# A change to a kernel

A Trainium2 kernel in raw Bass. Each change is traced through the code before it is run; then its result is given, and at the end why.

## The kernel

This version passes the check below. Parts that the changes do not touch are left out, as marked.

~~~python
from contextlib import ExitStack, contextmanager
import concourse.bass as bass
from concourse import mybir
P = 128
ALU = mybir.AluOpType
ACT = mybir.ActivationFunctionType
F32 = mybir.dt.float32
I32 = mybir.dt.int32
AX_X = mybir.AxisListType.X
WIN = 64
LAG = 2
CAPACITY_FACTOR = 1.25
# ... lines 13 to 15 left out
LN_TILES = 7
LN_BUFS = 4
MOST_FINS = 6
C_IDENT, C_TRI, C_IOTA, C_HALVES, C_ODD, C_RANK, C_SEG = 0, 128, 256, 320, 384, 448, 456
def segments_of(tiles):
    if tiles >= 90:
        last = [25, 25, 23]
        return [tiles - sum(last)] + last
    return [tiles - tiles // 2, tiles // 2]
def capacity_of(tokens, experts):
    return max(1, -int(-CAPACITY_FACTOR * tokens // experts))
def layout_of(n, e, experts):
    tiles = -(-n // P)
    edge_tiles = -(-e // P)
# ... lines 30 to 35 stand in the diff
    for c in caps:
# ... lines 37 to 43 stand in the diff
def paces_of(products, iterations):
    for pattern in ([2, 3, 3], [3, 3, 3], [4, 4, 3], [4, 4, 4]):
        paces = [2] + [pattern[j % 3] for j in range(iterations - 1)]
        if sum(paces) >= products:
            return paces
    return paces
def steps_of(tiles, seg, ffn, per_step):
    steps = [dict(agg=0), dict(agg=1)]
    node = f = k0 = place = 0
    last = len(seg) - 1
    ends = [seg[0], sum(seg[:last]), tiles]
    products, paces = [], [0] * tiles
    def plan_products(s):
        end = k0 + ffn[s] - EXTRA
        for k in range(k0, end):
            first = [("turn", k)] if k == k0 else []
            ahead = k + 2 < end
            products.append(first + [("layer1", k)] + [("rows", k + 2), ("weights1", k + 2)] * ahead)
            products.append([("turn", k + 1)] * (k + 1 < end) + [("layer2", k)] + [("weights2", k + 2)] * ahead)
    def take(it, n, s):
        n = min(n, len(products))
        if n:
            it["ops"] = [(max(0, i - n + 3) if n > 1 else 0, kind, k, buffer_of(s, last))
                         for i in range(n) for kind, k in products[i]]
            del products[:n]
    def fins(it, ready):
# ... lines 70 to 101 left out
    steps.append(dict(rank=tiles - 1, plan=last, slots=last))
    fins(steps[-1], ends[1])
    steps.append(dict(sched=last))
# ... lines 105 to 115 left out
    before = None
# ... lines 117 to 122 left out
MOVING = ("agg", "node", "rank", "fin", "done")
# ... lines 124 to 159 left out
def gnn_moe_kernel(nc, x, src_t, dst_t, w_t, w_gnn, b_gnn, gate_w, gate_b, w1, b1, w2, b2, consts, limits,
                   zeros, out, sizes):
    N, D = x.shape
    E8 = gate_w.shape[2]
    F = b1.shape[1] * b1.shape[2]
    FC = F // P
    KD = D // P
    HALF = FC // 2
# ... lines 168 to 173 stand in the diff
    NC, FINS = sizes["aggregate"], sizes["fins"]
    LATE_FINS = 2 * FINS
    WINDOWS = NC // WIN
    S = len(SEG)
    KTOT = sum(FFN)
    ROWS = BASE[-1]
    STEPS = steps_of(NT, SEG, FFN, FINS)
    TIMELINE = timeline_of(STEPS, NT)
    LN_ROWS = P * LN_TILES
    LN_FULL = N // LN_ROWS
    assert D == 2 * P and E8 == 8 and min(SEG) >= 7 and max(FFN) <= 48 and LAST_ROWS > 0
    ln_dram = nc.dram_tensor("normed", (N, D), F32).ap()
    x2_dram = nc.dram_tensor("x_after_gnn", (N, D), F32).ap()
    hbuf = nc.dram_tensor("rows_by_expert", (ROWS, D), F32).ap()
    KBUF = [0, FFN[0], sum(FFN[:-1]), KTOT]
    ybuf = [nc.dram_tensor(f"expert_outputs{g}", (max(KBUF[g + 1] - KBUF[g], 1) * P, D), F32).ap() for g in range(3)]
    with ExitStack() as ctx:
        def sb(name, shape, dt=F32):
            return ctx.enter_context(nc.sbuf_tensor(name, shape, dt))
        def psum(name, shape):
            return ctx.enter_context(nc.psum_tensor(name, shape, F32))
        def sem(name):
            return ctx.enter_context(nc.semaphore(name))
        aggT = sb("aggT", [P, KD, NC])
# ... lines 198 to 205 stand in the diff
        cst = sb("cst", [P, C_SEG + E8 * S])
        ones = sb("ones", [P, P])
        eps = sb("eps", [P, 1])
        wg_sb = sb("wg_sb", [P, KD, D])
# ... lines 210 to 215 stand in the diff
        hTs = sb("hTs", [P, KD, P])
        st6 = sb("st6", [P, 6])
        mv = sb("mv", [P, 2])
# ... lines 219 to 222 left out
        slot_i = sb("slot_i", [P, 1], I32)
        slots = sb("slots", [P, NT])
        chosen = sb("chosen", [P, NT])
        gain = sb("gain", [P, NT])
        seen = sb("seen", [P, E8])
        offs = sb("offs", [P, E8])
        WSZ = KD * F + FC * D + FC + D
        wsl = sb("wsl", [P, 2, WSZ])
        hin = sb("hin", [P, 2, D])
        hTf = sb("hTf", [P, KD, P])
        hmid = sb("hmid", [P, FC, P])
        yrow = sb("yrow", [P, 2, D])
# ... lines 235 to 241 stand in the diff
        finite = sb("finite", [P, NT])
        flag_i = sb("flag_i", [1, 2], I32)
        flag_bc = sb("flag_bc", [P, 1])
        ps_agg = psum("ps_agg", [P, 2, 512])
# ... lines 246 to 250 left out
        ident = cst[:, C_IDENT:C_IDENT + P]
        tri = cst[:, C_TRI:C_TRI + P]
        iota = cst[:, C_IOTA:C_IOTA + WIN]
        halves = cst[:, C_HALVES:C_HALVES + WIN]
        oddity = cst[:, C_ODD:C_ODD + WIN]
        rank8 = cst[:, C_RANK:C_RANK + E8]
        def w1_at(b):
            return wsl[:, b, 0:KD * F].rearrange("p (k f) -> p k f", k=KD)
        def w2_at(b):
            return wsl[:, b, KD * F:KD * F + FC * D].rearrange("p (c d) -> p c d", c=FC)
        def b1_at(b):
            return wsl[:, b, KD * F + FC * D:KD * F + FC * D + FC]
# ... lines 263 to 265 left out
        def ln_buf(u):
            return ln_space[:, u * LN_TILES * D:(u + 1) * LN_TILES * D].rearrange("p (t d) -> p t d", d=D)
        agg_flat = aggT[:, :, :].rearrange("p k c -> p (k c)")
        def yg_at(place):
# ... lines 270 to 280 stand in the diff
        s_memset = sem("s_memset")
        s_lnx = [sem(f"s_lnx{u}") for u in range(LN_BUFS)]
        s_lnmv = sem("s_lnmv")
        s_lnsd = sem("s_lnsd")
        s_lnrs = sem("s_lnrs")
        s_lny = sem("s_lny")
        s_lnst = [sem(f"s_lnst{u}") for u in range(LN_BUFS)]
# ... lines 288 to 292 left out
        s_flag = sem("s_flag")
        g_idx, g_msg, g_onehot, g_mm, g_dve = (sem(q) for q in ("g_idx", "g_msg", "g_onehot", "g_mm", "g_dve"))
        s_idx = [sem(f"s_idx{q}") for q in range(3)]
# ... lines 296 to 303 stand in the diff
            sem(q) for q in ("s_tr", "s_hTs", "s_log", "s_ls", "s_exp", "s_choice", "s_rank", "s_route", "s_scat"))
        s_slink, s_slotlink, s_ends, s_plan, s_pad, s_dummy = (
            sem(q) for q in ("s_slink", "s_slotlink", "s_ends", "s_plan", "s_pad", "s_dummy"))
# ... lines 307 to 318 left out
        def finite_col(f, r):
            return finite[0:r, bass.ds(f, 1)]
        def known(value):
            return isinstance(value, int)
        def later(value):
            return not (known(value) and value == 0)
        def hold(eng, name, semaphore, value):
            eng.wait_ge(semaphore, value)
            if not known(value):
                eng.sem_inc(s_held[name], 1)
        class Links:
            def __init__(self, eng, name, semaphore, start):
                self.eng, self.name, self.semaphore, self.start, self.n = eng, name, semaphore, start, 0
            def mark(self, instruction):
                instruction.then_inc(self.semaphore, 1)
                self.n += 1
            def wait(self):
                hold(self.eng, self.name, self.semaphore, self.start + self.n)
            def __call__(self, instruction):
                self.mark(instruction)
                self.wait()
# ... lines 340 to 346 left out
        def walk(eng, steps, sched=None, extra=None):
            used = {kind: [0] * LATE_FINS for kind in ("fin", "done")}
            for count, body, strides in TIMELINE:
# ... lines 350 to 361 left out
                with iterations(eng, count) as t:
                    here = {kind: list(of) for kind, of in used.items()}
                    for it in body:
                        at = {x: it[x] + t * strides.get(x, 0) if x in it else None for x in MOVING}
# ... lines 366 to 404 left out
        def half(k, b):
# ... lines 406 to 412 left out
        LN_TOTAL = LN_FULL + (N > LN_FULL * LN_ROWS)
# ... lines 414 to 434 left out
        def _(sp):
            sp.dma_start(dst_i, dst_t).then_inc(s_dst, 16)
            def load(b, u, again):
                if again is not None:
                    hold(sp, "sp", s_lnst[u], again)
                sp.dma_start(ln_buf(u), x[bass.ds(b * LN_ROWS, LN_ROWS), :].rearrange(
                    "(p t) d -> p t d", t=LN_TILES)).then_inc(s_lnx[u], 16)
# ... lines 442 to 464 left out
            if left % P:
                sp.dma_start(ln_buf(u)[0:left % P, left // P, :], x[N - left % P:N, :]).then_inc(s_lnx[u], 16)
# ... lines 467 to 475 left out
            def rows(k, b):
                first = sp.snap(sp.value_load(plan[0:1, bass.ds(k * 4 + 1, 1)], min_val=0, max_val=ROWS - P))
                if not (known(k) and k < 2):
                    hold(sp, "sp", s_ft, k - 1)
                sp.dma_start(hin[:, b, :], hbuf[bass.ds(first, P), :]).then_inc(s_hin[b], 16)
# ... lines 481 to 505 left out
            def load_x(n):
# ... lines 507 to 510 left out
                sp.dma_start(xt[0:r, :], x[bass.ds(n * P, r), :]).then_inc(s_xt, 16)
            def steps(a, n, m, ops, fins, done, it):
# ... lines 513 to 515 left out
                if n is not None:
                    r = rows_of(n)
                    hold(sp, "sp", s_x2, n + 1)
                    sp.dma_start(x2_dram[bass.ds(n * P, r), :], xt[0:r, :]).then_inc(s_x2st, 16)
                if fins and not later(fins[0][0]):
                    sp.wait_ge(s_x2st, 16 * NT)
                    sp.wait_ge(s_aggS, NT)
                for f, place, used in fins:
# ... lines 524 to 526 left out
                    sp.dma_start(xg_at(place)[0:r, :], x2_dram[bass.ds(f * P, r), :]).then_inc(s_xg[place], 16)
                experts_work(ops(1))
                experts_work(ops(2))
            def sched(s):
# ... lines 531 to 535 left out
                for e in range(E8):
                    row = sp.value_load(pads[0:1, s * E8 + e:s * E8 + e + 1], min_val=0, max_val=ROWS - P)
                    sp.dma_start(hbuf[bass.ds(row, P), :], zeros).then_inc(s_pad, 16)
# ... lines 539 to 549 left out
            def extra(s):
# ... lines 551 to 554 left out
                def skip():
                    for k, b in extra_tiles(s):
                        for signal, size in ((s_hin, 16), (s_w1, 32), (s_w2, 32)):
                            sp.wait_ge(signal[b], size * half(k, b))
# ... lines 559 to 564 left out
            with sp.If(redo >= 1):
                def again(f, r):
                    if later(f):
                        hold(sp, "sp", r_out, f * 16)
                    sp.dma_start(xg_at(1)[0:r, :], x2_dram[bass.ds(f * P, r), :]).then_inc(r_in, 16)
                    hold(sp, "sp", r_dve, f * LINKS_REDO + LINKS_REDO)
                    sp.dma_start(out[bass.ds(f * P, r), :], xg_at(1)[0:r, :]).then_inc(r_out, 16)
                each_row_tile(sp, again)
                sp.wait_ge(r_out, 16 * NT)
# ... lines 574 to 576 left out
        def _(pool):
            pool.memset(aggT[:, :, :], 0.0).then_inc(s_zero, 1)
# ... lines 579 to 603 left out
            def steps(a, n, m, ops, fins, done, it):
# ... lines 605 to 611 left out
                if fins and not later(fins[0][0]):
                    pool.wait_ge(s_aggS, NT)
# ... lines 614 to 650 left out
        def _(act):
# ... lines 652 to 656 left out
            def normalize(b, u, tiles):
                small = ln_small[:, u, 0:tiles, :]
                hold(act, "act", s_lnrs, b + 1)
                for t in range(tiles):
                    r = ln_rows(b, t)
                    last = nc.scalar.activation(ln_buf(u)[0:r, t, :], ln_buf(u)[0:r, t, :], ACT.Identity,
                                                bias=small[0:r, t, 9:10], scale=small[0:r, t, 8:9])
                last.then_inc(s_lny, 1)
# ... lines 665 to 673 left out
                else:
                    act.dma_start(ln_dram[bass.ds(b * LN_ROWS, LN_ROWS), :].rearrange(
                        "(p t) d -> p t d", t=LN_TILES), ln_buf(u)).then_inc(s_lnst[u], 16)
            ln_batches(act, deviation, normalize)
            def relu(k, b):
                hold(act, "act", s_w1[b], half(k, b) * 32 + 32)
                for c in range(FC):
                    if c % HALF == 0:
                        hold(act, "act", s_l1, k * 2 + c // HALF + 1)
                    ins = nc.scalar.activation(hmid[:, c, :], ps_h[:, c, :], ACT.Relu, bias=b1_at(b)[:, c:c + 1])
                    if c % HALF == HALF - 1:
                        ins.then_inc(s_relu, 1)
            def experts_work(ops, between=()):
                between = list(between)
                for kind, k, b, to in ops:
# ... lines 689 to 692 left out
                    elif kind == "layer2":
                        row = act.snap(act.value_load(plan[0:1, bass.ds(k * 4 + 2, 1)], min_val=0,
                                                      max_val=(KBUF[to + 1] - KBUF[to] - 1) * P))
                        hold(act, "act", s_y, k + 1)
                        act.dma_start(ybuf[to][bass.ds(row, P), :], yrow[:, b, :]).then_inc(s_yst[b], 16)
                check(between)
            def check(tiles):
                for f, place, used in tiles:
                    r = rows_of(f)
                    hold(act, "act", s_fin, f + 1)
                    nc.scalar.activation(junk[0:r, :], xg_at(place)[0:r, :], ACT.Copy, scale=0.0,
# ... lines 704 to 711 stand in the diff
                    hold(act, "act", s_added[2], min(n + LAG, NG) if known(n) else n + LAG)
                    if later(n):
                        hold(act, "act", s_n1, n)
                    nc.scalar.copy(aggS[:, :, :], aggT[:, :, bass.ds(n * P, P)]).then_inc(s_aggS, 1)
                if m is not None:
# ... lines 717 to 727 stand in the diff
                        hold(act, "act", s_log, n)
                    nc.scalar.copy(hTs[:, :, :], ps_tr[:, 0:D].rearrange("p (k t) -> p k t", k=KD)
                                   ).then_inc(s_hTs, 1)
                experts_work(ops(2))
            def extra(s):
                def skip():
                    act.wait_ge(s_relu, 2 * extra_tiles(s)[0][0])
                    act.sem_inc(s_relu, 2 * EXTRA)
                    for k, b in extra_tiles(s):
                        act.wait_ge(s_yst[b], 16 * half(k, b))
                        act.sem_inc(s_yst[b], 16)
                to = buffer_of(s, S - 1)
                if_needed(act, s, lambda k, b: experts_work([("layer1", k, b, to), ("layer2", k, b, to)]), skip)
            walk(act, steps, extra=extra)
        @block.tensor
# ... lines 743 to 750 stand in the diff
            pe.wait_ge(s_pre, 2)
            nc.tensor.transpose(ps_tr[0:1, 0:P], chk[:, 0:1], ident).then_inc(s_prepe, 1)
            pe.wait_ge(s_pre, 3)
            nc.tensor.matmul(ps_tr[:, P:P + 1], ones[0:1, :], chk[0:1, 2:3], start=True, stop=True
                             ).then_inc(s_prepe, 1)
            pe.wait_ge(s_flag, 1)
            fast = pe.value_load(flag_i[0:1, 0:1], min_val=0, max_val=1)
            with pe.If(fast < 1):
                with pe.Fori(0, NG) as g:
                    hold(pe, "pe", g_msg, g * (16 * G) + 16 * G)
                    with pe.Fori(0, WINDOWS) as w:
                        hold(pe, "pe", g_onehot, g * WINDOWS + w + 1)
                        for k in range(KD):
                            for j in range(G):
                                last = nc.tensor.matmul(ps_agg[:, 0, k * WIN:(k + 1) * WIN],
                                                        msg[:, j, k * P:(k + 1) * P], onehot[:, j, :],
                                                        start=j == 0, stop=j == G - 1)
                        last.then_inc(g_mm, 1)
            with pe.Else():
                pe.sem_inc(s_held["pe"], 1)
            def sub(a, q):
                hold(pe, "pe", s_msg[q], a * (16 * SUBS[q]) + 16 * SUBS[q])
                hold(pe, "pe", s_onehot[q], a + 1)
                if q == 2:
# ... lines 775 to 786 stand in the diff
                    hold(pe, "pe", s_x2, n)
                for k in range(KD):
                    last = nc.tensor.matmul(ps_x2[:, 0:D], aggS[:, k, :], wg_sb[:, k, :],
                                            start=k == 0, stop=k == KD - 1)
                last.then_inc(s_n1, 1)
            def turn_node(n):
                hold(pe, "pe", s_h, n + 1)
                if later(n):
                    hold(pe, "pe", s_route, n)
                for k in range(KD):
                    last = nc.tensor.transpose(ps_tr[:, k * P:(k + 1) * P], hrow[:, k * P:(k + 1) * P], ident)
                last.then_inc(s_tr, 1)
            def logits(n):
                hold(pe, "pe", s_hTs, n + 1)
                for k in range(KD):
                    last = nc.tensor.matmul(ps_tr[:, D:D + E8], hTs[:, k, :], gw_sb[:, k, :],
                                            start=k == 0, stop=k == KD - 1)
                last.then_inc(s_log, 1)
# ... lines 805 to 811 left out
            def turn_ffn(k, b):
# ... lines 813 to 815 left out
                for q in range(KD):
                    last = nc.tensor.transpose(ps_in[:, q * P:(q + 1) * P], hin[:, b, q * P:(q + 1) * P], ident)
                last.then_inc(s_ft, 1)
            def layer1(k, b):
                hold(pe, "pe", s_hTf, k + 1)
                hold(pe, "pe", s_w1[b], half(k, b) * 32 + 32)
                for c in range(FC):
                    for q in range(KD):
                        last = nc.tensor.matmul(ps_h[:, c, :], w1_at(b)[:, q, c * P:(c + 1) * P], hTf[:, q, :],
                                                start=q == 0, stop=q == KD - 1)
                    if c % HALF == HALF - 1:
                        last.then_inc(s_l1, 1)
            def layer2(k, b):
                hold(pe, "pe", s_w2[b], half(k, b) * 32 + 32)
                if later(k):
                    hold(pe, "pe", s_y, k)
                for c in range(FC):
                    if c % HALF == 0:
                        hold(pe, "pe", s_relu, k * 2 + c // HALF + 1)
                    last = nc.tensor.matmul(ps_y[:, 0:D], hmid[:, c, :], w2_at(b)[:, c, :],
                                            start=c == 0, stop=c == FC - 1)
                last.then_inc(s_l2, 1)
# ... lines 838 to 841 left out
            def steps(a, n, m, ops, fins, done, it):
                if a is not None:
                    sub(a, 0)
# ... lines 845 to 860 stand in the diff
                def work(k, b):
                    turn_ffn(k, b)
                    layer1(k, b)
# ... lines 864 to 872 left out
            nc.tensor.transpose(ps_tr[0:1, 0:P], fix[:, 0:1], ident).then_inc(s_redope, 1)
        @block.vector
        def _(dve):
# ... lines 876 to 878 left out
            def moments(b, u, tiles):
                small = ln_small[:, u, 0:tiles, :]
                hold(dve, "dve", s_lnx[u], ln_stores(u) if known(b) and b == LN_FULL
                     else b // LN_BUFS * 16 + 16 if known(b) else (b - u) * (16 // LN_BUFS) + 16)
                for t in range(tiles):
                    r = ln_rows(b, t)
                    last = dve.bn_stats(small[0:r, t, 0:6], ln_buf(u)[0:r, t, :])
                last.then_inc(s_lnc, 1)
                hold(dve, "dve", s_lnc, b + 1)
                for t in range(tiles):
                    r = ln_rows(b, t)
                    last = dve.bn_aggr(small[0:r, t, 6:8], small[0:r, t, 0:6])
                last.then_inc(s_lnmv, 1)
            def scales(b, u, tiles):
                link = Links(dve, "dve", s_lnl, b * 2)
                small = ln_small[:, u, 0:tiles, :]
# ... lines 895 to 899 left out
            dve.memset(ln_small[:, :, :, :], 0.0).then_inc(s_memset, 1)
            dve.wait_ge(s_memset, 3)
            link = Links(dve, "dve", sem("s_prelink"), 0)
            dve.wait_ge(s_dst, 16)
# ... lines 904 to 919 stand in the diff
            def scales_and_next(b, u, tiles):
                scales(b, u, tiles)
                if known(b):
                    if b < LN_TOTAL - 1:
                        moments(b + 1, (u + 1) % LN_BUFS, ln_tiles(b + 1))
                else:
                    moments(b + 1, (u + 1) % LN_BUFS, LN_TILES)
# ... lines 927 to 936 stand in the diff
            dve.sem_inc(s_pre, 1)
            dve.wait_ge(s_prepe, 2)
            link(dve.tensor_reduce(chk[0:1, 1:2], ps_tr[0:1, 0:P], AX_X, ALU.min))
            link(dve.tensor_scalar(chk[0:1, 2:3], chk[0:1, 1:2], 0.0, None, ALU.is_ge))
            dve.sem_inc(s_pre, 1)
            link.mark(dve.tensor_copy(flag_i[0:1, 0:1], chk[0:1, 2:3]))
            dve.wait_ge(s_prepe, 3)
            link.mark(dve.tensor_copy(flag_bc[:, :], ps_tr[:, P:P + 1]))
            link.mark(dve.memset(seen[:, :], 0.0))
            link.mark(dve.memset(hrow[:, :], 0.0))
            link.mark(dve.memset(xt[:, :], 0.0))
            link.mark(dve.tensor_copy(offs[:, :], cst[:, C_SEG:C_SEG + E8]))
            link.mark(dve.memset(finite[:, :], 0.0))
# ... lines 950 to 969 stand in the diff
                        wlink(dve.tensor_tensor(
                            onehot[:, :, :], onehot[:, :, :],
                            fix[:, 32:32 + G].unsqueeze(2).to_broadcast([P, G, WIN]), ALU.mult))
                        dve.sem_inc(g_onehot, 1)
                        hold(dve, "dve", g_mm, g * WINDOWS + w + 1)
                        columns = aggT[:, :, bass.ds(w * WIN, WIN)]
                        wlink(dve.tensor_tensor(
                            columns, columns, ps_agg[:, 0, 0:KD * WIN].rearrange("p (k c) -> p k c", k=KD), ALU.add))
                        wlink(dve.tensor_scalar(at, at, -float(WIN), None, ALU.add))
# ... lines 979 to 982 left out
            def prep(a, q):
                n = SUBS[q]
                col = a * G + OFF[q]
                dve.tensor_copy(idx[:, OFF[q]:OFF[q] + n], src_sb[:, bass.ds(col, n)]).then_inc(s_idx[q], 1)
                hot = onehot[:, OFF[q]:OFF[q] + n, :]
                dve.tensor_tensor(hot, iota.unsqueeze(1).to_broadcast([P, n, WIN]),
                                  rel[:, bass.ds(col, n)].unsqueeze(2).to_broadcast([P, n, WIN]), ALU.is_equal
                                  ).then_inc(s_eq, 1)
                hold(dve, "dve", s_eq, a * 3 + q + 1)
# ... lines 992 to 1005 stand in the diff
                link(dve.tensor_tensor(xt[:, :], xt[:, :], bg_sb[:, :], ALU.add))
            def norm_a(n, link):
                hold(dve, "dve", s_n1, n + 1)
                link.mark(dve.tensor_tensor(xt[:, :], xt[:, :], ps_x2[:, 0:D], ALU.add))
# ... lines 1010 to 1014 left out
            def norm_b(n, link):
                hold(dve, "dve", s_sd, n + 1)
                link(dve.reciprocal(rs[:, :], sd[:, :]))
                if later(n):
                    hold(dve, "dve", s_scat, n * 16)
                dve.tensor_scalar(hrow[:, :], xt[:, :], mv[:, 0:1], rs[:, 0:1], ALU.subtract, ALU.mult
# ... lines 1021 to 1023 left out
            def route_a(n, link):
                hold(dve, "dve", s_log, n + 1)
                link(dve.tensor_tensor(cols8(0), ps_tr[:, D:D + E8], gb_sb[:, :], ALU.add))
                link(dve.tensor_reduce(sc[:, 0:1], cols8(0), AX_X, ALU.max))
                link.mark(dve.tensor_scalar(cols8(1), cols8(0), sc[:, 0:1], None, ALU.subtract))
# ... lines 1029 to 1051 left out
            def copy_in(k, b):
# ... lines 1053 to 1055 left out
                dve.tensor_copy(hTf[:, :, :], ps_in[:, 0:D].rearrange("p (k t) -> p k t", k=KD)).then_inc(s_hTf, 1)
            def expert_out(k, b):
# ... lines 1058 to 1061 left out
                dve.tensor_tensor(yrow[:, b, :], ps_y[:, 0:D], b2_at(b), ALU.add).then_inc(s_y, 1)
            def final_index(f, place, used):
                if later(used):
                    hold(dve, "dve", s_yg[place], used * 16)
                dve.tensor_copy(yidx[:, place:place + 1], slots[:, bass.ds(f, 1)]).then_inc(s_yidx, 1)
            def final(f, place, used):
# ... lines 1068 to 1070 left out
                dve.scalar_tensor_tensor(out=xg_at(place)[0:r, :], in0=yg_at(place)[0:r, :],
                                         scalar=gain[0:r, bass.ds(f, 1)], in1=xg_at(place)[0:r, :],
                                         op0=ALU.mult, op1=ALU.add).then_inc(s_fin, 1)
            def experts_work(ops):
                for kind, k, b, to in ops:
                    if kind == "turn":
                        copy_in(k, b)
                    elif kind == "layer2":
                        expert_out(k, b)
            def steps(a, n, m, ops, fins, done, it):
                link = Links(dve, "dve", s_nlink, n * LINKS_NODE) if n is not None else None
                pieces = planning(it["plan"]) if "plan" in it else iter(())
                for fin in fins:
                    final_index(*fin)
# ... lines 1085 to 1112 stand in the diff
            def planning(s):
                T, K, k0 = SEG[s], FFN[s], sum(FFN[:s])
                link = Links(dve, "dve", s_slink, s * LINKS_PLAN)
# ... lines 1116 to 1118 left out
                ek, stk, at, odd = (fix2[:, 48 + j * 48:48 + j * 48 + K] for j in range(4))
                segrow = cst[:, C_SEG + s * E8:C_SEG + (s + 1) * E8]
                dve.wait_ge(s_route, sum(SEG[:s + 1]))
                link(dve.tensor_tensor(rows, seen[:, :], offs[:, :], ALU.add))
                link(dve.tensor_copy(pads[0:1, s * E8:(s + 1) * E8], rows[0:1, :]))
                dve.sem_inc(s_ends, 1)
                link(dve.tensor_tensor(n8, rows, segrow, ALU.subtract))
                link(dve.tensor_scalar(n8, n8, 1.0 / P, None, ALU.mult))
                cmp = fix[:, 0:E8 * (T + 1)].rearrange("p (e q) -> p e q", e=E8)
                link(dve.tensor_tensor(cmp, io[:, 0:T + 1].unsqueeze(1).to_broadcast([P, E8, T + 1]),
                                       n8.unsqueeze(2).to_broadcast([P, E8, T + 1]), ALU.is_lt))
                link(dve.tensor_reduce(nt, cmp, AX_X, ALU.add))
                link(dve.tensor_copy(cum, nt))
                for e in range(1, E8):
                    link(dve.tensor_tensor(cum[:, e:e + 1], cum[:, e:e + 1], cum[:, e - 1:e], ALU.add))
                yield
                half_tiles = fix[:, 0:WIN]
# ... lines 1136 to 1170 left out
            def point_to_outputs(s):
# ... lines 1172 to 1179 left out
                part, step = slots[:, n0:n0 + T], fix2[:, 48:48 + T]
# ... lines 1181 to 1199 left out
            dve.wait_ge(s_checked, NT)
# ... lines 1201 to 1210 left out
            with dve.If(redo >= 1):
                def again(f, r):
# ... lines 1213 to 1215 left out
                    dve.tensor_copy(yidx[:, 0:1], slots[:, bass.ds(f, 1)]).then_inc(r_idx, 1)
# ... lines 1217 to 1228 left out
def kernel(**inputs):
    import numpy as np
    import concourse.bacc as bacc
    from concourse.bass_utils import run_bass_kernel_spmd
    x = np.ascontiguousarray(inputs["x"])
    N, D = x.shape
# ... lines 1235 to 1237 left out
    z = layout_of(N, edges, experts)
    NT, COLS, S = z["tiles"], z["columns"], len(z["seg"])
    def by_tile(a, fill):
        a = np.asarray(a)
        whole = np.full(COLS * P, fill, a.dtype)
        whole[:edges] = a
        return np.ascontiguousarray(whole.reshape(COLS, P).T)
    consts = np.zeros((P, C_SEG + experts * S), np.float32)
    consts[:, C_IDENT:C_IDENT + P] = np.eye(P)
    consts[:, C_TRI:C_TRI + P] = np.triu(np.ones((P, P)), 1)
    consts[:, C_IOTA:C_IOTA + WIN] = np.arange(WIN)
    consts[:, C_HALVES:C_HALVES + WIN] = np.arange(WIN) // 2
    consts[:, C_ODD:C_ODD + WIN] = np.arange(WIN) % 2
# ... lines 1251 to 1257 stand in the diff
        return np.ascontiguousarray(np.moveaxis(a.reshape(*lead, r // P, P, c), -3, -2))
    arrays = dict(
        x=x, src_t=by_tile(inputs["src"], 0), dst_t=by_tile(inputs["dst"], N - 1),
        w_t=by_tile(inputs["edge_weight"], 0),
        w_gnn=rows(np.asarray(inputs["L0_gnn_W"]).T, P), b_gnn=np.asarray(inputs["L0_gnn_b"]).reshape(1, D),
        gate_w=rows(inputs["L0_ffn_gate_w"], P), gate_b=np.asarray(inputs["L0_ffn_gate_b"]),
        w1=rows(inputs["L0_ffn_w1"], P),
        b1=np.ascontiguousarray(np.asarray(inputs["L0_ffn_b1"]).reshape(experts, F // P, P).transpose(0, 2, 1)),
        w2=rows(inputs["L0_ffn_w2"], P),
        b2=np.ascontiguousarray(np.broadcast_to(np.asarray(inputs["L0_ffn_b2"])[:, None, :], (experts, P, D))),
        consts=consts, limits=np.ascontiguousarray(limits), zeros=np.zeros((P, D), np.float32),
# ... lines 1269 to 1272 left out
    out = nc.dram_tensor("out_x", (N, D), F32, kind="ExternalOutput").ap()
# ... lines 1274 to 1276 left out
~~~

## The check

Each version is built for the chip and then run in the instruction-level simulator with its race detector on. The run must end, and the outputs must be finite and agree with the reference within bounds. A version can fail by a data race, a semaphore race, a deadlock, NaN or inf, wrong values, a read of memory that it has not written, or a refusal by the build. The simulator fills memory that was never written with NaN and refuses most reads of bytes that still belong to an earlier tile.

## Change 1, to the kernel above

~~~diff
--- before.py
+++ after.py
@@ -30,6 +30,7 @@
     group = -(-edge_tiles // tiles)
     third = -(-group // 3)
     subs = [third, third, group - 2 * third]
+    halves = [[-(-n // 2), n // 2] for n in subs]
     seg = segments_of(tiles)
     caps = [P * (t + 1) for t in seg]
     base = [0]
@@ -37,7 +38,7 @@
         base.append(base[-1] + (experts + 1) * c)
     columns = -(-(n + WIN) // WIN) * WIN
     fins = min(MOST_FINS, columns // (4 * P))
-    return dict(tiles=tiles, aggregate=columns, fins=fins, group=group, subs=subs, seg=seg, caps=caps, base=base,
+    return dict(tiles=tiles, aggregate=columns, fins=fins, group=group, subs=subs, halves=halves, seg=seg, caps=caps, base=base,
                 columns=(tiles + 1) * group, ffn=[t + experts - 1 for t in seg])
 def buffer_of(s, last):
     return 2 if s == last else min(s, 1)
@@ -168,6 +169,10 @@
     NT, G, SUBS, SEG, CAPS, BASE, COLS, FFN = (sizes[q] for q in (
         "tiles", "group", "subs", "seg", "caps", "base", "columns", "ffn"))
     OFF = [0, SUBS[0], SUBS[0] + SUBS[1]]
+    HALVES = sizes["halves"]
+    BASES = 2 * len(SUBS)
+    HALF_OFF = [OFF[q] + h * HALVES[q][0] for q in range(3) for h in range(2)]
+    HALF_LEN = [HALVES[q][h] for q in range(3) for h in range(2)]
     NG = NT
     LAST_ROWS = N - (NT - 1) * P
     CAP = capacity_of(N, E8)
@@ -198,8 +203,8 @@
         src_sb = sb("src_sb", [P, COLS], I32)
         rel = sb("rel", [P, COLS])
         wgt = sb("wgt", [P, COLS])
-        base_bc = sb("base_bc", [P, 3 * (NG + 1)])
-        base_i = sb("base_i", [1, 3 * (NG + 1)], I32)
+        base_bc = sb("base_bc", [P, BASES * (NG + 1)])
+        base_i = sb("base_i", [1, BASES * (NG + 1)], I32)
         msg = sb("msg", [P, G, D])
         onehot = sb("onehot", [P, G, WIN])
         idx = sb("idx", [P, G], I32)
@@ -210,6 +215,7 @@
         bg_sb = sb("bg_sb", [P, D])
         gw_sb = sb("gw_sb", [P, KD, E8])
         gb_sb = sb("gb_sb", [P, E8])
+        pairs = sb("pairs", [P, 2, D])
         aggS = sb("aggS", [P, KD, P])
         xt = sb("xt", [P, D])
         hrow = sb("hrow", [P, D])
@@ -235,7 +241,7 @@
         plan = sb("plan", [1, 4 * KTOT], I32)
         pads = sb("pads", [1, E8 * S], I32)
         more_i = sb("more_i", [1, S], I32)
-        junk = sb("junk", [P, D])
+        junk = pairs[:, 0, :]
         fix = sb("fix", [P, 2 * D])
         fix2 = sb("fix2", [P, D])
         yidx = sb("yidx", [P, LATE_FINS], I32)
@@ -270,11 +276,11 @@
             return agg_flat[:, place * D:(place + 1) * D]
         def xg_at(place):
             return agg_flat[:, (LATE_FINS + place) * D:(LATE_FINS + place + 1) * D]
-        ln_small = sb("ln_small", [P, LN_BUFS, LN_TILES, 10])
+        ln_small = fix[:, 0:LN_BUFS * LN_TILES * 10].rearrange("p (u t c) -> p u t c", u=LN_BUFS, t=LN_TILES)
         msg_flat = msg[:, :, :].rearrange("p g d -> p (g d)")
         dst_i = msg_flat[:, 0:COLS].bitcast(I32)
-        lim_sb = msg_flat[:, COLS:COLS + 3 * (NG + 1)]
-        chk = msg_flat[:, COLS + 3 * (NG + 1):COLS + 6 * (NG + 1) + 8]
+        lim_sb = msg_flat[:, COLS:COLS + BASES * (NG + 1)]
+        chk = msg_flat[:, COLS + BASES * (NG + 1):COLS + 2 * BASES * (NG + 1) + 8]
         s_const = sem("s_const")
         s_dst = sem("s_dst")
         s_edges = sem("s_edges")
@@ -296,8 +302,10 @@
         s_onehot = [sem(f"s_onehot{q}") for q in range(3)]
         s_msg = [sem(f"s_msg{q}") for q in range(3)]
         s_mm = [sem(f"s_mm{q}") for q in range(3)]
+        s_pair, s_turned = sem("s_pair"), sem("s_turned")
         s_added = [sem(f"s_added{q}") for q in range(3)]
         s_eq = sem("s_eq")
+        s_half = sem("s_half")
         s_aggS, s_n1, s_xt, s_x2, s_x2st = (sem(q) for q in ("s_aggS", "s_n1", "s_xt", "s_x2", "s_x2st"))
         s_nlink, s_mv, s_sd, s_h = (sem(q) for q in ("s_nlink", "s_mv", "s_sd", "s_h"))
         s_tr, s_hTs, s_log, s_ls, s_exp, s_choice, s_rank, s_route, s_scat = (
@@ -704,8 +712,15 @@
                                          accum_out=finite_col(f, r)).then_inc(s_checked, 1)
                     hold(act, "act", s_checked, f + 1)
                     act.dma_start(out[bass.ds(f * P, r), :], xg_at(place)[0:r, :]).then_inc(s_out[place], 16)
+            def pair_out(a, q):
+                hold(act, "act", s_mm[q], a * 2 + 2)
+                if q == 2:
+                    hold(act, "act", s_turned, a * 3 + 1)
+                elif later(a):
+                    hold(act, "act", s_turned, a * 3 + q - 1)
+                nc.scalar.copy(pairs[:, q % 2, :], ps_agg[:, q % 2, 0:D]).then_inc(s_pair, 1)
             def steps(a, n, m, ops, fins, done, it):
-                if n is None and m is None:
+                if n is None and m is None and a is None:
                     experts_work(ops(0) + ops(1) + ops(2), done)
                     return
                 if n is not None:
@@ -717,11 +732,17 @@
                     hold(act, "act", s_ls, m + 1)
                     nc.scalar.activation(rt[:, 2 * E8:3 * E8], rt[:, E8:2 * E8], ACT.Exp,
                                          accum_out=sc[:, 1:2]).then_inc(s_exp, 1)
+                if a is not None:
+                    pair_out(a, 0)
                 experts_work(ops(0))
                 if n is not None:
                     hold(act, "act", s_mv, n + 1)
                     nc.scalar.activation(sd[:, :], mv[:, 1:2], ACT.Sqrt, bias=eps[:, 0:1]).then_inc(s_sd, 1)
+                if a is not None:
+                    pair_out(a, 1)
                 experts_work(ops(1))
+                if a is not None:
+                    pair_out(a, 2)
                 if n is not None:
                     hold(act, "act", s_tr, n + 1)
                     if later(n):
@@ -743,8 +764,8 @@
         def _(pe):
             pe.wait_ge(s_memset, 2)
             pe.wait_ge(s_pre, 1)
-            for q in range(3):
-                firsts = rel[0:1, OFF[q]:OFF[q] + NG * G + 1:G]
+            for q in range(BASES):
+                firsts = rel[0:1, HALF_OFF[q]:HALF_OFF[q] + NG * G + 1:G]
                 last = nc.tensor.matmul(ps_h[:, q, 0:NG + 1], ones[0:1, :], firsts, start=True, stop=True)
             last.then_inc(s_prepe, 1)
             pe.wait_ge(s_const, 80)
@@ -775,12 +796,21 @@
                     hold(pe, "pe", s_added[0], a + 1)
                 elif later(a):
                     hold(pe, "pe", s_added[2 - q], a)
+                for i in range(HALVES[q][0]):
+                    for h in range(2):
+                        if i < HALVES[q][h]:
+                            j = HALF_OFF[2 * q + h] + i
+                            ins = nc.tensor.matmul(ps_agg[h * WIN:(h + 1) * WIN, q % 2, 0:D],
+                                                   onehot[:, j, :], msg[:, j, :],
+                                                   start=i == 0, stop=i == HALVES[q][h] - 1)
+                            if i == HALVES[q][h] - 1:
+                                ins.then_inc(s_mm[q], 1)
+            def turn_pair(a, q):
+                hold(pe, "pe", s_pair, a * 3 + q + 1)
                 for k in range(KD):
-                    for j in range(OFF[q], OFF[q] + SUBS[q]):
-                        last = nc.tensor.matmul(ps_agg[:, q % 2, k * WIN:(k + 1) * WIN],
-                                                msg[:, j, k * P:(k + 1) * P], onehot[:, j, :],
-                                                start=j == OFF[q], stop=j == OFF[q] + SUBS[q] - 1)
-                last.then_inc(s_mm[q], 1)
+                    last = nc.tensor.transpose(ps_agg[:, q % 2, D + k * P:D + (k + 1) * P],
+                                               pairs[:, q % 2, k * P:(k + 1) * P], ident)
+                last.then_inc(s_turned, 1)
             def gnn(n):
                 hold(pe, "pe", s_aggS, n + 1)
                 if later(n):
@@ -845,16 +875,21 @@
                 if m is not None:
                     ranks(m)
                 experts_work(ops(0))
+                if a is not None:
+                    turn_pair(a, 0)
                 if n is not None:
                     gnn(n)
                 if a is not None:
                     sub(a, 1)
                 experts_work(ops(1))
                 if a is not None:
+                    turn_pair(a, 1)
                     sub(a, 2)
                 if n is not None:
                     turn_node(n)
                 experts_work(ops(2))
+                if a is not None:
+                    turn_pair(a, 2)
                 if n is not None:
                     logits(n)
             def extra(s):
@@ -904,16 +939,16 @@
             link(dve.tensor_copy(rel[:, :], dst_i))
             dve.sem_inc(s_pre, 1)
             dve.wait_ge(s_prepe, 1)
-            firsts = base_bc[:, :].rearrange("p (g q) -> p g q", q=3)
-            for q in range(3):
+            firsts = base_bc[:, :].rearrange("p (g q) -> p g q", q=BASES)
+            for q in range(BASES):
                 link.mark(dve.tensor_copy(firsts[:, :, q], ps_h[:, q, 0:NG + 1]))
             link.wait()
             link.mark(dve.tensor_copy(base_i[0:1, :], base_bc[0:1, :]))
             rel3 = rel[:, :].rearrange("p (g j) -> p g j", j=G)
-            for q in range(3):
-                part = rel3[:, :, OFF[q]:OFF[q] + SUBS[q]]
-                link.mark(dve.tensor_tensor(part, part, firsts[:, :, q:q + 1].to_broadcast([P, NG + 1, SUBS[q]]),
-                                            ALU.subtract))
+            for q in range(BASES):
+                part = rel3[:, :, HALF_OFF[q]:HALF_OFF[q] + HALF_LEN[q]]
+                link.mark(dve.tensor_tensor(part, part, firsts[:, :, q:q + 1].to_broadcast(
+                    [P, NG + 1, HALF_LEN[q]]), ALU.subtract))
             def first_moments(b, u, tiles):
                 if known(b) and b == 0:
                     moments(b, u, tiles)
@@ -927,10 +962,10 @@
             ln_batches(dve, first_moments, scales_and_next)
             dve.wait_ge(s_const, 80)
             dve.wait_ge(s_edges, 48)
-            link(dve.tensor_tensor(chk[:, 8:8 + 3 * (NG + 1)], base_bc[:, :], lim_sb, ALU.subtract))
+            link(dve.tensor_tensor(chk[:, 8:8 + BASES * (NG + 1)], base_bc[:, :], lim_sb, ALU.subtract))
             link.mark(dve.tensor_reduce(chk[:, 3:4], rel[:, :], AX_X, ALU.min))
             link.mark(dve.tensor_reduce(chk[:, 4:5], rel[:, :], AX_X, ALU.max))
-            link(dve.tensor_reduce(chk[:, 5:6], chk[:, 8:8 + 3 * (NG + 1)], AX_X, ALU.min))
+            link(dve.tensor_reduce(chk[:, 5:6], chk[:, 8:8 + BASES * (NG + 1)], AX_X, ALU.min))
             link(dve.tensor_scalar(chk[:, 4:5], chk[:, 4:5], -1.0, float(WIN - 1), ALU.mult, ALU.add))
             link(dve.tensor_tensor(chk[:, 3:4], chk[:, 3:4], chk[:, 4:5], ALU.min))
             link(dve.tensor_tensor(chk[:, 0:1], chk[:, 3:4], chk[:, 5:6], ALU.min))
@@ -950,20 +985,22 @@
             link.wait()
             dve.sem_inc(s_flag, 1)
             dve.wait_ge(s_zero, 1)
+            dve.wait_ge(s_lny, LN_TOTAL)
             fast = dve.value_load(flag_i[0:1, 0:1], min_val=0, max_val=1)
             with dve.If(fast < 1):
                 at = fix[:, 0:G]
                 with dve.Fori(0, NG) as g:
-                    glink = Links(dve, "dve", g_dve, g * (5 + 4 * WINDOWS))
+                    glink = Links(dve, "dve", g_dve, g * (2 + BASES + 4 * WINDOWS))
                     glink(dve.tensor_copy(idx[:, :], src_sb[:, bass.ds(g * G, G)]))
                     dve.sem_inc(g_idx, 1)
-                    for q in range(3):
+                    for q in range(BASES):
+                        at_q = at[:, HALF_OFF[q]:HALF_OFF[q] + HALF_LEN[q]]
                         glink.mark(dve.tensor_tensor(
-                            at[:, OFF[q]:OFF[q] + SUBS[q]], rel[:, bass.ds(g * G + OFF[q], SUBS[q])],
-                            base_bc[:, bass.ds(g * 3 + q, 1)].to_broadcast([P, SUBS[q]]), ALU.add))
+                            at_q, rel[:, bass.ds(g * G + HALF_OFF[q], HALF_LEN[q])],
+                            base_bc[:, bass.ds(g * BASES + q, 1)].to_broadcast([P, HALF_LEN[q]]), ALU.add))
                     glink(dve.tensor_copy(fix[:, 32:32 + G], wgt[:, bass.ds(g * G, G)]))
                     with dve.Fori(0, WINDOWS) as w:
-                        wlink = Links(dve, "dve", g_dve, g * (5 + 4 * WINDOWS) + w * 4 + 5)
+                        wlink = Links(dve, "dve", g_dve, g * (2 + BASES + 4 * WINDOWS) + w * 4 + 2 + BASES)
                         wlink(dve.tensor_tensor(
                             onehot[:, :, :], iota.unsqueeze(1).to_broadcast([P, G, WIN]),
                             at.unsqueeze(2).to_broadcast([P, G, WIN]), ALU.is_equal))
@@ -992,14 +1029,21 @@
                 dve.tensor_tensor(hot, hot, wgt[:, bass.ds(col, n)].unsqueeze(2).to_broadcast([P, n, WIN]),
                                   ALU.mult).then_inc(s_onehot[q], 1)
             def sub(a, q):
-                first = dve.snap(dve.value_load(base_i[0:1, bass.ds(a * 3 + q, 1)], min_val=0, max_val=N - 1))
-                hold(dve, "dve", s_mm[q], a + 1)
-                prev, val = (2, a) if q == 0 else (q - 1, a + 1)
-                if not (known(a) and a == 0 and q == 0):
-                    hold(dve, "dve", s_added[prev], val)
-                columns = aggT[:, :, bass.ds(first, WIN)]
-                dve.tensor_tensor(columns, columns, ps_agg[:, q % 2, 0:KD * WIN].rearrange("p (k c) -> p k c", k=KD), ALU.add
-                                  ).then_inc(s_added[q], 1)
+                for h in range(2):
+                    first = dve.snap(dve.value_load(base_i[0:1, bass.ds(a * BASES + 2 * q + h, 1)],
+                                                    min_val=0, max_val=N - 1))
+                    if h == 0:
+                        hold(dve, "dve", s_turned, a * 3 + q + 1)
+                        prev, val = (2, a) if q == 0 else (q - 1, a + 1)
+                        if not (known(a) and a == 0 and q == 0):
+                            hold(dve, "dve", s_added[prev], val)
+                    else:
+                        hold(dve, "dve", s_half, a * 3 + q + 1)
+                    columns = aggT[:, :, bass.ds(first, WIN)]
+                    half = ps_agg[:, q % 2, D:2 * D].rearrange("p (k c) -> p k c", k=KD)[:, :, h * WIN:(h + 1) * WIN]
+                    dve.tensor_tensor(columns, columns, half, ALU.add).then_inc(s_added[q] if h else s_half, 1)
+            def next_prep(a, q):
+                hold(dve, "dve", s_mm[q], a * 2 + 2)
                 prep(a + 1, q)
             def bias(n, link):
                 hold(dve, "dve", s_xt, n * 16 + 16)
@@ -1085,28 +1129,34 @@
                 for tile in done:
                     final(*tile)
                 if a is not None:
-                    sub(a, 0)
+                    next_prep(a, 0)
                 if m is not None:
                     route_b(m, Links(dve, "dve", s_nlink, m * LINKS_NODE + LINKS_NODE - LINKS_RANK))
                 if n is not None:
                     bias(n, link)
                 next(pieces, None)
                 experts_work(ops(0))
+                if a is not None:
+                    sub(a, 0)
                 if n is not None:
                     norm_a(n, link)
                 if a is not None:
-                    sub(a, 1)
+                    next_prep(a, 1)
                 next(pieces, None)
                 experts_work(ops(1))
+                if a is not None:
+                    sub(a, 1)
                 if n is not None:
                     norm_b(n, link)
                 if a is not None:
-                    sub(a, 2)
+                    next_prep(a, 2)
                 for _ in pieces:
                     pass
                 if "slots" in it:
                     point_to_outputs(it["slots"])
                 experts_work(ops(2))
+                if a is not None:
+                    sub(a, 2)
                 if n is not None:
                     route_a(n, link)
                     assert link.n == LINKS_NODE - LINKS_RANK, link.n
@@ -1251,7 +1301,8 @@
     consts[:, C_RANK:C_RANK + experts] = experts - np.arange(experts)
     for s in range(S):
         consts[:, C_SEG + s * experts:C_SEG + (s + 1) * experts] = z["base"][s] + z["caps"][s] * np.arange(experts)
-    limits = np.broadcast_to(np.repeat(P * (np.arange(NT + 1) - 1), 3).astype(np.float32), (P, 3 * (NT + 1)))
+    bases = 2 * len(z["subs"])
+    limits = np.broadcast_to(np.repeat(P * (np.arange(NT + 1) - 1), bases).astype(np.float32), (P, bases * (NT + 1)))
     def rows(a, chunk):
         a = np.asarray(a)
         *lead, r, c = a.shape
~~~

### Trace

1. Hunks in diff order.
- layout: `halves` splits each of the three sub-groups in two.
- `HALVES`, `BASES` = 6, `HALF_OFF`, `HALF_LEN` are added.
- `base_bc` and `base_i` grow to 6·(NG+1) columns.
- New SBUF `pairs` [P,2,D]; `junk` becomes `pairs[:, 0, :]`.
- `ln_small` becomes a view of `fix[:, 0:280]`.
- `lim_sb` and `chk` widen inside `msg_flat`, and `chk` starts later.
- New semaphores `s_pair`, `s_turned`, `s_half`.
- ACT: `pair_out`, and a changed early return.
- PE: six preamble matmuls into `ps_h`, new `sub`, `turn_pair`, a new step order.
- DVE: preamble over six bases, a wait on `s_lny`, slow-path counts, `sub` in two adds, `next_prep`, a new step order.
- Host: `limits` widened.

2. Indices. With sub-group sizes [6,6,4], for example, halves are [3,3],[3,3],[2,2] and `HALF_OFF` is 0,3,6,9,12,14. The last `firsts` column is HALF_OFF + NG·G, below COLS = (NG+1)·G. An odd size such as 5 gives [3,2], covered by `if i < HALVES[q][h]`. A sub-group of one tile would give a zero half and only one `s_mm` increment; the problem size is not printed, so this stays a small risk. `chk` has 6(NG+1)+8 columns and the slice `8:8 + BASES * (NG + 1)` ends at its edge.

3. Does `ps_h[:, q, 0:NG + 1]` reach q = 5 legally? It needs FC ≥ 6. The allocation is left out. `ps_h[:, c, :]` runs over FC, and the `HALF` split with a semaphore increment per half fits FC = 8 over two banks. Each of the six matmuls is a complete one-instruction group, so a bank bit clear by a later one costs nothing.

4. New matmul: stationary `onehot[:, j, :]` is 128×64 and moving `msg[:, j, :]` is 128×256, so the output is 64×256 at partition 0 or 64. The two halves are open together in one bank: h0 start, h1 start, h0, h1 and so on. Does h1's start clear h0's bits? The Trainium skill's PSUM page limits the clear to the bank on the 32-partition quadrants written, and says groups in different quadrants of one bank are independent. Quadrants 0-1 and 2-3 are disjoint. Both use all 128 rows, so they differ by column tile, which that page allows in one bank. Closed.

5. Layout arithmetic. `pairs` row h·64+c holds window column c of half h. The transpose of feature chunk k lands at `D + k * P`, giving features on partitions and h·64+c on columns. DVE takes `[:, :, h * WIN:(h + 1) * WIN]` of the two chunks. This matches `aggT[:, :, first:first+WIN]`. Columns 0:256 plus 256:512 exactly fill the 2 KiB bank. The add has one PSUM input and one SBUF input, which is legal. `pair_out` reads all 128 partitions, all written by the two halves.

6. PSUM order, bank 0. `sub(a,0)` gives `s_mm[0]` = 2a+2; ACT copies; `s_pair` reaches 3a+1; PE transposes; `s_turned` reaches 3a+1; DVE adds h0 (`s_half`), then h1 (`s_added[0]`). PE `sub(a,2)` holds `s_added[0], a + 1`. After the same chain for q=2, `sub(a+1,0)` holds `s_added[2], a+1`. Bank 1 is guarded by `s_added[1], a`. So the three engines never meet in a bank, and each transpose finds no group open there. Closed by those holds.

7. `pairs` reuse. For q=0, slot 0 was last read by `turn_pair(a-1,2)`, which brings `s_turned` to 3a. The ACT wait is `a * 3 + q - 1`, that is 3a-1, one short. Is this a write-after-read race? ACT also holds `s_mm[0], a * 2 + 2`. PE `sub(a,0)` itself holds `s_added[2], a`, which DVE posts only after `s_turned` ≥ 3(a-1)+3 = 3a. So the read completed before the matmuls that ACT waits for. For a=1: the wait is 2, the need is 3, and `s_added[2]` ≥ 1 supplies it. For q=1 the need is 3a-1 and the wait is 3a. For q=2 the need and wait are 3a+1. The short number is harmless.

8. Semaphore counts. `s_mm[q]` gets two increments per a, both from PE; the shorter half may increment first, but every printed wait is for 2a+2. `s_half` gets one increment per (a,q) and is awaited at 3a+q+1. The Pool lines are left out; if Pool read `s_mm`, its unit would be stale, but the gather's `s_idx[q]` increment follows DVE's `s_mm` wait in `next_prep`, which already orders `msg` reuse.

9. aggT hazards. Windows of h0 and h1 may overlap; h1 holds `s_half` before its add, and the next sub-group holds `s_added[prev]`, incremented by h1. Reads by ACT at tile n need `s_added[2]` ≥ n+LAG, and the limit P·(g-1) on each of six bases keeps later groups out of those columns.

10. Deadlock over one step with a, n, m all present.
- PE: sub0, ranks, ops0, turn0, gnn, sub1, ops1, turn1, sub2, turn_node, ops2, turn2, logits.
- ACT: aggS, exp, pair0, ops0, sqrt, pair1, ops1, pair2, hTs, ops2.
- DVE: prep0, route_b, bias, ops0, sub0, norm_a, prep1, ops1, sub1, norm_b, prep2, ops2, sub2, route_a.
- pair0 needs sub0 and the previous step's turn1; ops0 on three engines follows that. turn0 needs pair0. DVE sub0 needs turn0. norm_a needs gnn, which precedes sub1. The square root needs norm_a. pair1 needs sub1 and the previous step's turns.
- ops1 on ACT sits after the square root and pair1, both reachable before PE ops1. sub2 needs DVE sub0, earlier. norm_b needs the square root; turn_node needs norm_b; pair2 needs sub2, ahead of hTs. turn2 needs pair2, logits needs hTs, and route_a needs logits after DVE sub2.
- aggS(n) needs group n+1; the first two steps carry only agg, so that group belongs to the preceding step. No cycle.

11. First steps (a=0, n and m None). The early return now also demands `a is None`, so ACT runs all three copies. With a present, is `done` work dropped? Finishing tiles need `s_aggS` ≥ NT, so they cannot share a step with a.

12. `junk` alias. `check` writes slot 0 after `s_fin`, which DVE posts in `final`, long after it waited on the last `s_turned`. The PE read is ordered before it.

13. `ln_small` alias. ACT's `normalize` reads scales and biases from it; DVE first writes `fix` in the slow path or planning. The added `dve.wait_ge(s_lny, LN_TOTAL)` covers every batch, each incrementing `s_lny` once. The memset still writes the view before use, and 280 columns fit in 512. The preamble's flag arithmetic uses `chk`, inside `msg`, not `fix`.

14. Slow path: one idx copy, six adds and one weight copy make 2 + BASES links; four per window follow. This agrees with both starts. The preamble link counts itself.

15. Space: `pairs` adds 2048 B, `junk` returns 1024 and `ln_small` 1120, while the base tables add 24·(NG+1) B together. The full total cannot be formed.

16. Weighing. No printed line shows a certain fault. Residual risks are unprinted sizes: FC, a sub-group of one tile, and SBUF room. The riskiest new access is the overwrite of `pairs` slot 0 at q=0 behind a wait one too low; it is closed by `hold(pe, "pe", s_added[2 - q], a)` ahead of the matmuls that `pair_out` awaits. The forecast is a pass.

Verdict before the run: it passes the check (chance of passing: 80 in 100).

### Result

The version passed the check. It also gave the right result on a Trainium2 chip.

## Why change 1 passed

A near version failed with a data race:

~~~text
PsumBankConflict: PSUM bank conflict (core 0): PE WRITE(ps_agg) and the earlier DVE READ(ps_agg) both use PSUM bank 0, partitions 0-31, and nothing orders them: the earlier instruction is DVE instruction #272 and engine PE is only synchronized with DVE instructions through #267.
Prior Instruction I-18515 : DVE TensorTensor out=[dt.float32@aggT_set:R[DVE_tmp_18518][[25216, 128], [12608, 2], [1, 64]]] in=[dt.float32@aggT_set:R[DVE_tmp_18518][[25216, 128], [12608, 2], [1, 64]], dt.float32@ps_agg_set+320:[[1024, 128], [128, 2], [1, 64]]] op=AluOpType.add  update:S[s_added0]++1
[cut]
~~~

From that version to this one:

~~~diff
--- before.py
+++ after.py
@@ -793,4 +793,8 @@
                 hold(pe, "pe", s_msg[q], a * (16 * SUBS[q]) + 16 * SUBS[q])
                 hold(pe, "pe", s_onehot[q], a + 1)
+                if q == 2:
+                    hold(pe, "pe", s_added[0], a + 1)
+                elif later(a):
+                    hold(pe, "pe", s_added[2 - q], a)
                 for i in range(HALVES[q][0]):
                     for h in range(2):
@@ -804,8 +808,4 @@
             def turn_pair(a, q):
                 hold(pe, "pe", s_pair, a * 3 + q + 1)
-                if q == 2:
-                    hold(pe, "pe", s_added[0], a + 1)
-                elif later(a):
-                    hold(pe, "pe", s_added[2 - q], a)
                 for k in range(KD):
                     last = nc.tensor.transpose(ps_agg[:, q % 2, D + k * P:D + (k + 1) * P],
@@ -986,4 +986,5 @@
             dve.sem_inc(s_flag, 1)
             dve.wait_ge(s_zero, 1)
+            dve.wait_ge(s_lny, LN_TOTAL)
             fast = dve.value_load(flag_i[0:1, 0:1], min_val=0, max_val=1)
             with dve.If(fast < 1):
~~~

It most easily breaks where PE starts a new sub-group in a bank whose transposed half DVE is still adding. Transposes now write columns `D:2 * D` of the same bank that the matmuls fill at `0:D`, so disjoint columns give no protection: the PSUM page of the Trainium skill makes a collision a matter of bank and quadrant, not address.

The passing version holds `s_added[0], a + 1` (q == 2) or `s_added[2 - q], a` in PE `sub`, ahead of the matmuls. For bank 0, `sub(a,2)` therefore waits for both half adds of q = 0, since `s_added[q]` is posted only by h = 1.

The near version held these in `turn_pair`, after the matmuls. There `sub` itself held only `s_msg` and `s_onehot`, and DVE posts `s_onehot[2]` for group a in `prep(a, 2)`, which is called (for a > 0 by `next_prep(a - 1, 2)`) before DVE reaches `sub(a, 0)`, so that wait does not cover the adds. The message names a DVE add that reads `ps_agg` at +320 (256 + 64, the second half) and posts `s_added0`, against a PE write in bank 0. The printed part does not name the PE instruction, but in that version the transposes stand behind the holds, which leaves a `sub` matmul. The rule comes from the message and that page.

The other differing line, `dve.wait_ge(s_lny, LN_TOTAL)`, concerns `fix`, not this conflict; its absence alone was not run.

The trace in hindsight. Step 6 decided it: `sub(a,2)` holds `s_added[0], a + 1`, and step 7 reuses the same holds for `pairs`. The near run shows the hold's place matters. Steps 2, 3 and 15 rested on sizes that are left out (sub-group lengths, FC, total SBUF); step 8 left Pool's waits open. The pass settles that the build accepts those sizes and that the tested run meets no hang; the chip run gave the right result too.

To carry over. When a second stage writes other columns of a PSUM bank, check that the wait for the bank's last reader stands before the first engine write of the next round, not before the later stage.
